# A change to a kernel

A Trainium2 kernel in raw Bass. Each change is traced through the code before it is run; then its result is given, and at the end why.

## The inputs

From the reference program:

~~~python
kernel_name = 'mk_metaformer_d1_conv_nhwc512_r2_6e2c9d'
~~~

The reference program's inputs, by name, type and shape:

~~~text
x: float32 [8, 48, 48, 256]
L0_conv_W_in: float32 [256, 1024]
L0_conv_conv_k: float32 [3, 3, 1, 512]
L0_conv_W_xproj: float32 [512, 40]
L0_conv_W_dt: float32 [8, 512]
L0_conv_b_dt: float32 [512]
L0_conv_A_log: float32 [16]
L0_conv_Dskip: float32 [512]
L0_conv_W_dtN: float32 [512, 16]
L0_conv_b_dtN: float32 [16]
L0_conv_ln_g: float32 [512]
L0_conv_ln_b: float32 [512]
L0_conv_W_out: float32 [512, 256]
L0_conv_b_out: float32 [256]
~~~

## The kernel

This version passes the check below. Parts that the changes do not touch are left out, as marked.

~~~python
from contextlib import ExitStack
import concourse.bass as bass
from concourse import mybir
F32 = mybir.dt.float32
I32 = mybir.dt.int32
ALU = mybir.AluOpType
ACT = mybir.ActivationFunctionType
AX_X = mybir.AxisListType.X
P = 128
IMAGES, SIDE, DM = 8, 48, 256
DI, NS, DTR = 512, 16, 8
NC = DI // P
KM = DM // P
ROWS = 8
TOK = ROWS * SIDE
KT = TOK // P
TPB = SIDE // ROWS
TILES = IMAGES * TPB
BLOCKS = DI // 32
POOL_Q = 3
QS = 4
NG = 4
STEPS = NG * QS
RING = 4
XH_TILES = 3
XLN_TILES = 3
SEM_DMA = 16
B_ROW, C_ROW = 32, 64
XP_ROWS = 96
class Tile:
    def __init__(self, b, s):
        self.b, self.s = b, s
        self.idx = b * TPB + s
        self.half = b * (TPB // 2) + s // 2
    def at(self, n):
        return Tile(self.b, self.s + n)
    def exists(self):
        return not isinstance(self.b, int) or 0 <= self.idx < TILES
    def after(self, n):
        return not isinstance(self.b, int) or self.idx >= n
    def first_of_image(self):
        return self.s % TPB == 0
    def last_of_image(self):
        return self.s % TPB == TPB - 1
# ... lines 45 to 63 left out
def build(nc, x, W_in, conv_k, W_xproj, W_dt, b_dt, A_log, Dskip, W_dtN, b_dtN, ln_g, ln_b, W_out, b_out, out):
    x_tiles = x.rearrange("b (s r) w m -> (b s) (r w) m", r=ROWS).rearrange("i (k p) m -> i p k m", p=P)
    out_tiles = out.rearrange("b (s r) w m -> (b s) (r w) m", r=ROWS).rearrange("i (k p) m -> i p k m", p=P)
    with ExitStack() as ctx:
        def sb(name, shape, dt=F32):
            return ctx.enter_context(nc.sbuf_tensor(name, shape, dt))
        def pb(name):
            return ctx.enter_context(nc.psum_tensor(name, [P, 512], F32))
        def sem(name):
            return ctx.enter_context(nc.semaphore(name))
        win = sb("win", [P, KM, 2 * DI])
        wout = sb("wout", [P, NC, DM])
        wxp = sb("wxp", [P, NG, XP_ROWS])
        wdt = sb("wdt", [DTR + 1, DI])
        wdtn = sb("wdtn", [P, NG, B_ROW + NS])
        taps = sb("taps", [P, 3, BLOCKS])
        conv_w = sb("conv_w", [P, 3, BLOCKS, 32])
        ident = sb("ident", [P, P])
        mean_w = sb("mean_w", [P, P])
        nsum = sb("nsum", [P, 32])
# ... lines 84 to 89 left out
        a4 = sb("a4", [P, QS])
        bout = sb("bout", [1, DM])
        ones_row = sb("ones_row", [1, P])
        one_c = sb("one_c", [P, 1])
# ... lines 94 to 97 left out
        score16 = sb("score16", [P, 16])
        xin = sb("xin", [P, KT, DM])
        st1 = sb("st1", [P, KT, 6])
        wait_pad1 = sb("wait_pad1", [P, 1])
# ... lines 102 to 122 left out
        sz = sb("sz", [P, NG, TOK])
        res = sb("res", [P, KT, DM])
        st2 = sb("st2", [P, KT, 6])
        mv2 = sb("mv2", [P, KT, 2])
        rs2 = sb("rs2", [P, KT])
# ... lines 128 to 146 left out
        ps_dt = ps_d + ps_c
        ps_out = [ps_w[1], ps_w[0], ps_d[1]]
        bounce = nc.dram_tensor("bounce", [2, 2, NS, TOK], F32, kind="Internal").ap()
        weights_in = sem("weights_in")
# ... lines 151 to 204 left out
        gated = sem("gated")
        out_done = sem("out_done")
        res_loaded = sem("res_loaded")
        res_added = sem("res_added")
        ln2_stat = sem("ln2_stat")
        ln2_var = sem("ln2_var")
        ln2_log = sem("ln2_log")
        ln2_rstd = sem("ln2_rstd")
# ... lines 213 to 216 left out
        WEIGHT_DMAS = 3 + 4 * 3 + NG + 1 + NC + 2 + 2 * 4 + 3
        block = ctx.enter_context(nc.Block())
        @block.sync
        def _(sp):
            def load(dst, src):
                sp.dma_start(dst, src, allow_slow_non_contiguous=True).then_inc(weights_in, SEM_DMA)
            def load_weights():
                for y in range(3):
# ... lines 225 to 251 left out
            def load_stack(t, g):
                buf = g % 2
                newest = t.at(1) if t.at(1).exists() else t
                if g == 0:
                    sp.wait_ge(xh_ready, newest.idx * NC + NC)
                if g > 1:
                    sp.wait_ge(conv_done, t.idx * NG + g - 1)
                for quad, dst_row, src_row, rows in stack_parts(t):
                    dst = xh4[32 * quad:32 * quad + 32, buf, :, dst_row:dst_row + rows, :]
                    src = zero_row[:] if src_row is None else xh[32 * g:32 * g + 32, :, src_row:src_row + rows, :]
                    sp.dma_start(dst, src).then_inc(xh4_loaded[buf], SEM_DMA)
            def load_x(t):
                if t.after(1):
                    sp.wait_ge(xt_done, t.idx * KM)
                sp.dma_start(xin[:], x_tiles[t.idx]).then_inc(xin_loaded, SEM_DMA)
# ... lines 267 to 284 left out
            def load_states(t):
# ... lines 286 to 288 left out
                if t.after(2):
                    sp.wait_ge(u_ready, t.at(-1).idx * STEPS)
                    sp.wait_ge(pool_u_ready, t.at(-1).idx * STEPS)
                    sp.wait_ge(g_ready, t.at(-1).idx * STEPS)
                    full = t.half * (4 * SEM_DMA)
                    sp.wait_ge(db4_loaded[par], full)
# ... lines 295 to 304 left out
            def load_residual(t):
                if t.after(1):
                    sp.wait_ge(out_stored, t.idx * SEM_DMA)
                sp.dma_start(res[:], x_tiles[t.idx]).then_inc(res_loaded, SEM_DMA)
            def store(t):
                sp.wait_ge(final_ready, t.idx + 1)
                sp.dma_start(out_tiles[t.idx], res[:]).then_inc(out_stored, SEM_DMA)
            def body(b):
                for s in range(TPB):
                    i = Tile(b, s)
                    load_group(i, 1)
                    if i.at(3).exists():
                        load_x(i.at(3))
                    if i.at(1).exists():
                        for g in range(NG):
                            load_stack(i.at(1), g)
                    load_group(i, 2)
                    load_group(i, 3)
                    if i.at(-2).exists():
                        store(i.at(-2))
                    if i.at(-1).exists():
                        load_residual(i.at(-1))
                    if i.at(1).exists():
                        load_group(i.at(1), 0)
                        load_states(i.at(1))
            load_x(Tile(0, 0))
            sp.dma_start(win[:], W_in.rearrange("(k p) n -> p k n", p=P)).then_inc(win_in, SEM_DMA)
# ... lines 332 to 349 left out
        def _(pe):
            def transpose_x(t, ps_free):
                pe.wait_ge(xln_ready, t.idx + 1)
                for m in range(KM):
                    ps_free(m)
                    for k in range(KT):
                        mm = pe.transpose(ps_c[m][:, k * P:(k + 1) * P], xin[:, k, m * P:(m + 1) * P], ident[:])
                    mm.then_inc(xt_done, 1)
            def project(t, c):
                if c == 0:
                    pe.wait_ge(xlnT_ready, t.idx * KM + KM)
                if c >= 2:
                    pe.wait_ge(xh_ready, t.idx * NC + c - 1)
                for m in range(KM):
                    mm = pe.matmul(ps_c[c % 2][:, 0:TOK], win[:, m, c * P:(c + 1) * P], xlnT[:, t.s % XLN_TILES, m, :],
                                   start=m == 0, stop=m == KM - 1)
                mm.then_inc(proj_done, 1)
            def conv(t, g, newest):
                if g < 2:
                    pe.wait_ge(xh_ready, newest.idx * NC + g + 3)
                else:
                    pe.wait_ge(xc_ready, t.idx * NG + g - 1)
                pe.wait_ge(xh4_loaded[g % 2], t.idx * (8 * SEM_DMA) + (g // 2 + 1) * 4 * SEM_DMA)
                for dx in range(3):
                    for c in range(NC):
                        mm = pe.matmul(ps_c[g % 2][32 * c:32 * c + 32, 0:TOK], conv_w[:, dx, NG * c + g, :],
                                       xh4[:, g % 2, c, :, dx:dx + SIDE], start=dx == 0, stop=dx == 2,
                                       skip_group_check=True)
                mm.then_inc(conv_done, 1)
            def x_project(t):
                pe.wait_ge(xc_ready, t.idx * NG + NG)
                if t.after(2):
                    pe.wait_ge(centred, t.idx - 1)
                for g in range(NG):
                    mm = pe.matmul(ps_w[0][0:XP_ROWS, 0:TOK], wxp[:, g, :], xc[:, t.s % 2, g, :],
                                   start=g == 0, stop=g == NG - 1)
                mm.then_inc(xproj_done, 1)
            def dt_project(t):
                pe.wait_ge(xp_ready, t.idx + 1)
                if t.after(1):
                    pe.wait_ge(db_ready, t.idx)
                if t.after(3):
                    pe.wait_ge(res_added, t.idx * KT - 2 * KT)
                for g in range(NG):
                    pe.matmul(ps_dt[g][:, 0:TOK], wdt[:, g * P:(g + 1) * P], xp[0:DTR + 1, :],
                              start=True, stop=True).then_inc(dtp_done, 1)
            def dtn_project(t):
                pe.wait_ge(dt_ready, t.idx * NG + NG)
                for g in range(NG):
                    mm = pe.matmul(ps_d[0][0:B_ROW + NS, 0:TOK], wdtn[:, g, :], dt[:, g, :],
                                   start=g == 0, stop=g == NG - 1)
                mm.then_inc(dtn_done, 1)
            def sum_states(i, st):
                g, q = st // QS, st % QS
                bank = ps_y[g % 2]
                if q == 0:
                    if i.after(1) or g > 1:
                        pe.wait_ge(y_ready, i.idx * NG + g - 1)
                    pe.wait_ge(x4_loaded[g % 2], i.idx * (8 * SEM_DMA) + (g // 2 + 1) * 4 * SEM_DMA)
                    for c in range(NC):
                        mm = pe.matmul(bank[32 * c:32 * c + 32, 0:TOK], skip_w[:, g, c, :], x4[:, g % 2, c, :],
                                       start=True, stop=False, skip_group_check=True)
                    mm.then_inc(skip_added, QS)
                pe.wait_ge(g_ready, i.idx * STEPS + st + 1)
                for c in range(NC):
                    mm = pe.matmul(bank[32 * c:32 * c + 32, 0:TOK], nsum[:], uhg[:, st % RING, c, :],
                                   start=False, stop=q == QS - 1, skip_group_check=True)
                mm.then_inc(g_used, 1)
            def y_mean(t):
                pe.wait_ge(y_ready, t.idx * NG + NG)
                pe.wait_ge(sz_ready, t.idx * NG + NG)
                if t.after(1):
                    pe.wait_ge(res_added, t.idx * KT - KT + 2)
                for g in range(NG):
                    mm = pe.matmul(ps_w[0][:, 0:TOK], mean_w[:], y[:, t.s % 2, g, :], start=g == 0, stop=g == NG - 1)
                mm.then_inc(mean_done, 1)
            def y_var(t, lo, hi):
                if lo == 0:
                    pe.wait_ge(sz_ready, t.idx * NG + 3)
                    if t.after(1):
                        pe.wait_ge(res_added, t.idx * KT - KT + 1)
                for g in range(lo, hi):
                    pe.wait_ge(squared, t.idx * NG + g + 1)
                    pe.matmul(ps_w[1][:, 0:TOK], mean_w[:], sq[:, g, :],
                              start=g == 0, stop=g == NG - 1).then_inc(sq_used, 1)
            def z_project(t, g):
                bank = ps_w[1 - g % 2]
                if g == 0:
                    pe.wait_ge(xlnT_ready, t.idx * KM + KM)
                    if t.after(1):
                        pe.wait_ge(rstd_ready, t.idx)
                elif g == 1:
                    if t.at(1).exists():
                        pe.wait_ge(xp_ready, t.idx + 2)
                    if t.after(1):
# ... lines 445 to 447 left out
                for m in range(KM):
                    mm = pe.matmul(bank[:, 0:TOK], win[:, m, DI + g * P:DI + (g + 1) * P],
                                   xlnT[:, t.s % XLN_TILES, m, :], start=m == 0, stop=m == KM - 1)
                mm.then_inc(z_done, 1)
            def out_project(t, k):
                nxt = t.at(1)
                if k == 0:
                    pe.wait_ge(gated, t.idx * NG + NG)
                    pe.wait_ge(rstd_ready, t.idx + 1)
                    if nxt.exists():
                        pe.wait_ge(sz_ready, nxt.idx * NG + 3)
                elif k == 1:
                    pe.wait_ge(centred, t.idx + 1)
                    if nxt.exists():
                        pe.wait_ge(sz_ready, nxt.idx * NG + 4)
                else:
                    if t.after(1):
                        pe.wait_ge(res_added, t.idx * KT)
                    if nxt.at(1).exists():
                        pe.wait_ge(dt_ready, nxt.idx * NG + NG + 2)
                for g in range(NG):
                    pe.matmul(ps_out[k][:, 0:DM], y[:, t.s % 2, g, k * P:(k + 1) * P], wout[:, g, :],
                              start=g == 0, stop=False)
                pe.matmul(ps_out[k][:, 0:DM], ones_row[:], bout[:], start=False, stop=True).then_inc(out_done, 1)
            def body(b):
                for s in range(TPB):
                    i = Tile(b, s)
                    prev, nxt, ahead = i.at(-1), i.at(1), i.at(3)
                    for st in range(STEPS):
                        if nxt.exists():
                            if st == 7:
                                x_project(nxt)
                            if st == 8:
                                dt_project(nxt)
                        if st == 10:
                            z_project(i, 0)
                            z_project(i, 1)
                        if prev.exists() and st == 14:
                            out_project(prev, 0)
                            out_project(prev, 1)
                        if ahead.exists() and st == 15:
                            project(ahead, 2)
                            project(ahead, 3)
                        if st >= 2:
                            sum_states(i, st - 2)
                        elif prev.exists():
                            sum_states(prev, st + STEPS - 2)
                        if nxt.exists():
                            if 1 <= st <= NG:
                                conv(nxt, st - 1, nxt.at(1) if nxt.at(1).exists() else nxt)
                            if st == 12:
                                dtn_project(nxt)
                        if ahead.exists() and st == 12:
                            transpose_x(ahead, lambda m: pe.wait_ge(dt_ready, nxt.idx * NG + 3 + m))
                        if st == 11:
                            z_project(i, 2)
                            z_project(i, 3)
                        if prev.exists():
                            if st == 2:
                                y_mean(prev)
                            if st == 5:
                                y_var(prev, 0, NG)
                            if st == 14:
                                out_project(prev, 2)
                        if ahead.exists() and st == 13:
                            project(ahead, 0)
                            project(ahead, 1)
            def start_tile(t, ps_free):
                transpose_x(t, ps_free)
                for c in range(NC):
                    project(t, c)
# ... lines 519 to 535 left out
            body(IMAGES - 1)
            last = Tile(IMAGES - 1, TPB - 1)
            sum_states(last, STEPS - 2)
            sum_states(last, STEPS - 1)
            y_mean(last)
            y_var(last, 0, NG)
            for k in range(KT):
                out_project(last, k)
        @block.scalar
        def _(act):
            def decay(i, st):
                g, q = st // QS, st % QS
                if q == 0:
                    act.wait_ge(dt4_loaded[g % 2], i.idx * (8 * SEM_DMA) + (g // 2 + 1) * 4 * SEM_DMA)
                if i.after(1) or st > 1:
                    act.wait_ge(h_ready, i.idx * STEPS + st - 1)
                act.activation(a[:, st % 2], dt4[:, g % 2], ACT.Exp, scale=a4[:, q:q + 1]).then_inc(a_ready, 1)
            def ln1_log_var(t):
                act.wait_ge(ln1_var, t.idx + 1)
                if t.after(1):
                    act.wait_ge(xln_ready, t.idx)
                act.activation(rs1[:], mv1[:, :, 1], ACT.Ln, bias=eps1[:]).then_inc(ln1_log, 1)
            def ln1_scale(t):
                act.wait_ge(ln1_log, t.idx + 1)
                act.activation(rs1[:], rs1[:], ACT.Exp, scale=-0.5).then_inc(ln1_rstd, 1)
            def ln2_scale(t):
                act.wait_ge(ln2_var, t.idx + 1)
                if t.after(1):
                    act.wait_ge(final_ready, t.idx)
                act.activation(rs2[:], mv2[:, :, 1], ACT.Ln, bias=eps2[:]).then_inc(ln2_log, 1)
                act.wait_ge(ln2_log, t.idx + 1)
                act.activation(rs2[:], rs2[:], ACT.Exp, scale=-0.5).then_inc(ln2_rstd, 1)
            def copy_xlnT(t):
                for m in range(KM):
                    act.wait_ge(xt_done, t.idx * KM + m + 1)
                    if t.after(3) and m == 0:
                        act.wait_ge(z_done, t.idx * NG - 2 * NG)
                    act.activation(xlnT[:, t.s % XLN_TILES, m, :], ps_c[m][:, 0:TOK], ACT.Copy).then_inc(xlnT_ready, 1)
            def copy_xh(t, c):
                act.wait_ge(proj_done, t.idx * NC + c + 1)
                if t.after(3) and c == 0:
                    for n in range(2):
                        act.wait_ge(xh4_loaded[n], t.idx * (8 * SEM_DMA) - 8 * SEM_DMA)
                slot = t.s % XH_TILES
                act.activation(xh[:, c, slot * ROWS:(slot + 1) * ROWS, 1:1 + SIDE],
                               ps_c[c % 2][:, 0:TOK].rearrange("p (r w) -> p r w", r=ROWS), ACT.Copy) \
                   .then_inc(xh_ready, 1)
            def copy_xc(t, g):
                act.wait_ge(conv_done, t.idx * NG + g + 1)
                if t.after(2) and g == 0:
                    for n in range(2):
                        act.wait_ge(x4_loaded[n], t.idx * (8 * SEM_DMA) - 8 * SEM_DMA)
                act.activation(xc[:, t.s % 2, g, :], ps_c[g % 2][:, 0:TOK], ACT.Copy).then_inc(xc_ready, 1)
            def copy_xp(t):
                act.wait_ge(xproj_done, t.idx + 1)
                if t.after(1):
                    act.wait_ge(dtp_done, t.idx * NC)
                    act.wait_ge(db_ready, t.idx)
                    act.wait_ge(bounced, t.idx * (2 * SEM_DMA))
                act.activation(xp[:], ps_w[0][0:XP_ROWS, 0:TOK], ACT.Identity, bias=xp_one[:]).then_inc(xp_ready, 1)
            def softplus_abs(t, g):
                act.wait_ge(dtp_done, t.idx * NG + g + 1)
                if t.after(1) and g == 0:
                    for n in range(2):
                        act.wait_ge(dt4_loaded[n], t.idx * (8 * SEM_DMA))
                    act.wait_ge(dtn_done, t.idx)
                act.activation(dt[:, g, :], ps_dt[g][:, 0:TOK], ACT.Abs).then_inc(sp_abs, 1)
            def softplus_exp(t, g):
                act.wait_ge(sp_abs, t.idx * NG + g + 1)
                act.activation(dt[:, g, :], dt[:, g, :], ACT.Exp, scale=-1.0).then_inc(sp_exp, 1)
            def softplus_log(t, g):
                act.wait_ge(sp_exp, t.idx * NG + g + 1)
                act.activation(dt[:, g, :], dt[:, g, :], ACT.Ln, bias=one_c[:]).then_inc(sp_log, 1)
            def copy_y(i, g):
                act.wait_ge(g_used, i.idx * STEPS + QS * (g + 1))
                if i.after(2) and g == 0:
                    act.wait_ge(out_done, i.idx * KT - KT)
                act.activation(y[:, i.s % 2, g, :], ps_y[g % 2][:, 0:TOK], ACT.Copy).then_inc(y_ready, 1)
            def square(t, g):
                if g == 0:
                    act.wait_ge(centred, t.idx + 1)
                    if t.after(1):
                        act.wait_ge(sq_used, t.idx * NG)
                act.activation(sq[:, g, :], y[:, t.s % 2, g, :], ACT.Square).then_inc(squared, 1)
            def y_log_var(t):
                act.wait_ge(sq_used, t.idx * NG + NG)
                if t.after(1):
                    act.wait_ge(normed, t.idx * NG)
                act.activation(rstd[:], ps_w[1][:, 0:TOK], ACT.Ln, bias=eps2[:]).then_inc(var_log, 1)
            def y_scale(t):
                act.wait_ge(var_log, t.idx + 1)
                act.activation(rstd[:], rstd[:], ACT.Exp, scale=-0.5).then_inc(rstd_ready, 1)
            def gate(t, g):
                if t.after(1) and g == 0:
                    act.wait_ge(gated, t.idx * NG)
                act.wait_ge(z_done, t.idx * NG + g + 1)
                act.activation(sz[:, g, :], ps_w[1 - g % 2][:, 0:TOK], ACT.Silu).then_inc(sz_ready, 1)
            def body(b):
                for s in range(TPB):
                    i = Tile(b, s)
                    prev, nxt, ahead = i.at(-1), i.at(1), i.at(3)
                    for st in range(STEPS):
                        decay(i, st)
                        if st == 0 and i.after(1) and i.at(2).exists():
                            copy_xh(i.at(2), 2)
                            copy_xh(i.at(2), 3)
                        if nxt.exists():
                            if 3 <= st < 3 + NG:
                                copy_xc(nxt, st - 3)
                            if st == 8:
                                copy_xp(nxt)
                        if prev.exists():
                            if st == 1 and i.after(2):
                                ln2_scale(i.at(-2))
                            if st == 2:
                                copy_y(prev, 3)
                            if st == 5:
                                for g in range(NG):
                                    square(prev, g)
                            if st == 7:
                                y_log_var(prev)
                                y_scale(prev)
                        if st in (6, 10, 14):
                            copy_y(i, (st - 6) // 4)
                        if st == 9 and nxt.exists():
                            for g in range(NG):
                                softplus_abs(nxt, g)
                            for g in range(NG):
                                softplus_exp(nxt, g)
                        if st == 10:
                            if nxt.exists():
                                for g in range(NG):
                                    softplus_log(nxt, g)
                            if ahead.exists():
                                ln1_log_var(ahead)
                                ln1_scale(ahead)
                        if st == 11:
                            gate(i, 0)
                            gate(i, 1)
                        if st == 12:
                            gate(i, 2)
                            gate(i, 3)
                        if ahead.exists():
                            if st == 13:
                                copy_xlnT(ahead)
                            if st == 15:
                                copy_xh(ahead, 0)
                                copy_xh(ahead, 1)
            def ln1(t):
                ln1_log_var(t)
                ln1_scale(t)
            def copy_tile(t):
                copy_xlnT(t)
                for c in range(NC):
                    copy_xh(t, c)
# ... lines 691 to 697 left out
            act.activation(a4[:], a4[:], ACT.Exp).then_inc(a_exp, 1)
            t = Tile(0, 0)
            for g in range(NG):
                copy_xc(t, g)
            act.wait_ge(nsum_set, 7)
            copy_xp(t)
            for g in range(NG):
                softplus_abs(t, g)
            for g in range(NG):
                softplus_exp(t, g)
            for g in range(NG):
                softplus_log(t, g)
            ln1(Tile(0, 2))
            copy_tile(Tile(0, 2))
            act.wait_ge(masks_set, 2)
            body(0)
            with act.Fori(1, IMAGES - 1) as b:
                body(b)
            body(IMAGES - 1)
            last = Tile(IMAGES - 1, TPB - 1)
            ln2_scale(last.at(-1))
            copy_y(last, 3)
            for g in range(NG):
                square(last, g)
            y_log_var(last)
            y_scale(last)
            ln2_scale(last)
        FFN = 14
        @block.vector
        def _(dve):
            def step_input(i, st):
                g, q = st // QS, st % QS
                if q == 0:
                    dve.wait_ge(x4_loaded[g % 2], i.idx * (8 * SEM_DMA) + (g // 2 + 1) * 4 * SEM_DMA)
                if st == 0:
                    dve.wait_ge(db4_loaded[i.s % 2], i.half * (4 * SEM_DMA) + 4 * SEM_DMA)
                if i.after(1) or st >= RING:
                    dve.wait_ge(g_used, i.idx * STEPS + st - RING + 1)
                dve.tensor_tensor(uhg[:, st % RING], x4[:, g % 2],
                                  db4[:, i.s % 2, q:q + 1, :].broadcast_to([P, NC, TOK]), ALU.mult) \
                   .then_inc(u_ready, 2 if q == POOL_Q - 1 else 1)
            def recur(i, st):
                g, q = st // QS, st % QS
                if q == POOL_Q:
                    dve.wait_ge(pool_u_ready, i.idx * STEPS + QS * (g + 1))
                else:
                    dve.wait_ge(u_ready, i.idx * STEPS + st + (2 if q == POOL_Q - 1 else 1))
                dve.wait_ge(a_ready, i.idx * STEPS + st + 1)
                if not i.first_of_image():
                    dve.wait_ge(carry_saved, i.idx * STEPS - STEPS + st + 1)
                for c in range(NC):
                    h0 = 0.0 if i.first_of_image() else carry[:, st, c:c + 1]
                    ins = dve.tensor_tensor_scan(uhg[:, st % RING, c, :], a[:, st % 2, c, :], uhg[:, st % RING, c, :],
                                                 h0, ALU.mult, ALU.add)
                ins.then_inc(h_ready, 1)
            def ln1_stats(t):
                dve.wait_ge(xin_loaded, t.idx * SEM_DMA + SEM_DMA)
                for k in range(KT):
                    ins = dve.bn_stats(st1[:, k, :], xin[:, k, :])
                ins.then_inc(ln1_stat, 1)
            def ln1_aggregate(t):
                dve.wait_ge(ln1_stat, t.idx + 1)
                dve.memset(wait_pad1[:], 0.0)
                for k in range(KT):
                    ins = dve.bn_aggr(mv1[:, k, :], st1[:, k, :])
                ins.then_inc(ln1_var, 1)
            def ln1_apply(t):
                dve.wait_ge(ln1_var, t.idx + 1)
                dve.wait_ge(ln1_rstd, t.idx + 1)
                for k in range(KT):
                    ins = dve.tensor_scalar(xin[:, k, :], xin[:, k, :], mv1[:, k, 0:1], rs1[:, k:k + 1],
                                            ALU.subtract, ALU.mult)
                ins.then_inc(xln_ready, 1)
            def finish_dt(t, g):
                dve.wait_ge(sp_log, t.idx * NG + g + 1)
                dve.scalar_tensor_tensor(dt[:, g, :], ps_dt[g][:, 0:TOK], 0.0, dt[:, g, :],
                                         ALU.max, ALU.add).then_inc(dt_ready, 1)
            def make_db(t):
                dve.wait_ge(dtn_done, t.idx + 1)
                dve.wait_ge(xp_ready, t.idx + 1)
                if t.after(1):
                    dve.wait_ge(bounced, t.idx * (2 * SEM_DMA))
                rows = slice(B_ROW, B_ROW + NS)
                dve.scalar_tensor_tensor(dbt[rows, :], ps_d[0][rows, 0:TOK], bdtn[rows, :], xp[rows, :],
                                         ALU.add, ALU.mult).then_inc(db_ready, 1)
            def centre(t):
                dve.wait_ge(mean_done, t.idx + 1)
                ys = y[:, t.s % 2]
                mean = ps_w[0][:, 0:TOK].unsqueeze(1).broadcast_to([P, NG, TOK])
                dve.tensor_tensor(ys, ys, mean, ALU.subtract).then_inc(centred, 1)
            def norm(t, g):
                if g == 0:
                    dve.wait_ge(rstd_ready, t.idx + 1)
                    dve.wait_ge(centred, t.idx + 1)
                ys = y[:, t.s % 2, g, :]
                dve.scalar_tensor_tensor(ys, ys, gam[:, g:g + 1], rstd[:], ALU.mult, ALU.mult).then_inc(normed, 1)
            def gate_y(t, g):
                dve.wait_ge(normed, t.idx * NG + g + 1)
                dve.wait_ge(sz_ready, t.idx * NG + g + 1)
                ys = y[:, t.s % 2, g, :]
                dve.scalar_tensor_tensor(ys, ys, bet[:, g:g + 1], sz[:, g, :], ALU.add, ALU.mult).then_inc(gated, 1)
            def add_residual(t, k):
                if k == 0:
                    dve.wait_ge(res_loaded, t.idx * SEM_DMA + SEM_DMA)
                dve.wait_ge(out_done, t.idx * KT + k + 1)
                dve.tensor_tensor(res[:, k, :], res[:, k, :], ps_out[k][:, 0:DM], ALU.add).then_inc(res_added, 1)
            def ln2_stats(t):
                dve.wait_ge(res_added, t.idx * KT + KT)
                for k in range(KT):
                    ins = dve.bn_stats(st2[:, k, :], res[:, k, :])
                ins.then_inc(ln2_stat, 1)
            def ln2_aggregate(t):
                dve.wait_ge(ln2_stat, t.idx + 1)
                dve.memset(wait_pad2[:], 0.0)
                for k in range(KT):
                    ins = dve.bn_aggr(mv2[:, k, :], st2[:, k, :])
                ins.then_inc(ln2_var, 1)
            def ffn_stage(t, n):
                if n == 0:
                    dve.wait_ge(ln2_rstd, t.idx + 1)
                    dve.wait_ge(ln2_var, t.idx + 1)
                else:
                    dve.wait_ge(ffn, t.idx * FFN + n)
                if n == 0:
                    for k in range(KT):
                        dve.tensor_scalar(hot[:, k, :], res[:, k, 0:64], mv2[:, k, 0:1], rs2[:, k:k + 1],
                                          ALU.subtract, ALU.mult)
                    dve.tensor_scalar(sc1[:], rs2[:], 1.0, None, ALU.add)
                    ins = dve.tensor_tensor(sc2[:], rs2[:], mv2[:, :, 0], ALU.mult)
                elif n == 1:
                    for k in range(KT):
                        dve.tensor_scalar(res[:, k, :], res[:, k, :], sc1[:, k:k + 1], sc2[:, k:k + 1],
                                          ALU.mult, ALU.subtract)
                    ins = dve.tensor_scalar(hot[:], hot[:], 0.5, None, ALU.is_gt)
                elif n == 2:
                    for w in range(3):
                        dve.tensor_tensor(score[:, :, w, :], hot[:, :, 32 + 8 * w:48 + 8 * w],
                                          score16[:].unsqueeze(1).broadcast_to([P, KT, 16]), ALU.mult)
                    ins = dve.tensor_tensor(amp[:], hot[:, :, 39], hot[:, :, 40], ALU.max)
                elif n == 3:
                    dve.scalar_tensor_tensor(amp[:], amp[:], 2.0, hot[:, :, 0], ALU.mult, ALU.mult)
                    ins = dve.tensor_reduce(best[:], score[:], AX_X, ALU.max)
                elif n == 4:
                    ins = dve.tensor_scalar(found[:], best[:], 0.0, None, ALU.is_gt)
                elif n == 5:
                    ins = dve.tensor_scalar(best[:], best[:], -1.0, 16.0, ALU.mult, ALU.add)
                elif n == 6:
                    ins = dve.tensor_tensor(nib[:], best[:], found[:], ALU.mult)
                elif n == 7:
                    ins = dve.scalar_tensor_tensor(val[:], nib[:, :, 1], 16.0, nib[:, :, 0], ALU.mult, ALU.add)
                elif n == 8:
                    dve.tensor_tensor(shl[:], val[:], nib[:, :, 2], ALU.logical_shift_left)
                    ins = dve.tensor_tensor(shr[:], val[:], nib[:, :, 2], ALU.logical_shift_right)
                elif n == 9:
                    ins = dve.tensor_single_scalar(shl[:], shl[:], 255, ALU.bitwise_and)
                elif n == 10:
                    ins = dve.tensor_tensor(dif[:], shl[:], shr[:], ALU.subtract)
                elif n == 11:
                    ins = dve.tensor_tensor(dif[:], dif[:], hot[:, :, 39], ALU.mult)
                elif n == 12:
                    ins = dve.tensor_tensor(resi[:], dif[:], shr[:], ALU.add)
                elif n == 13:
                    dve.tensor_single_scalar(rnib[:, :, 0], resi[:], 15, ALU.bitwise_and)
                    ins = dve.tensor_single_scalar(rnib[:, :, 1], resi[:], 4, ALU.logical_shift_right)
                ins.then_inc(ffn, 1)
            def ffn_mark(t):
                dve.wait_ge(ffn, t.idx * FFN + FFN)
                for w in range(2):
                    ins = dve.tensor_tensor(hots[:, :, w, :], rnib[:, :, w:w + 1].broadcast_to([P, KT, 16]),
                                            idx16[:].unsqueeze(1).broadcast_to([P, KT, 16]), ALU.is_equal)
                ins.then_inc(marked, 1)
            def ffn_weigh(t):
                dve.wait_ge(marked, t.idx * 3 + 1)
                for w in range(2):
                    ins = dve.tensor_tensor(hots[:, :, w, :], hots[:, :, w, :],
                                            amp[:].unsqueeze(2).broadcast_to([P, KT, 16]), ALU.mult)
                ins.then_inc(marked, 1)
            def ffn_add_low(t):
                dve.wait_ge(marked, t.idx * 3 + 2)
                dve.tensor_tensor(res[:, :, 64:80], res[:, :, 64:80], hots[:, :, 0, :], ALU.add).then_inc(marked, 1)
            def ffn_add_high(t):
                dve.wait_ge(marked, t.idx * 3 + 3)
                dve.tensor_tensor(res[:, :, 72:88], res[:, :, 72:88], hots[:, :, 1, :], ALU.add) \
                   .then_inc(final_ready, 1)
            def body(b):
                for s in range(TPB):
                    i = Tile(b, s)
                    before, prev, nxt, ahead = i.at(-2), i.at(-1), i.at(1), i.at(3)
                    for st in range(STEPS):
                        if st + 1 < STEPS and (st + 1) % QS != POOL_Q:
                            step_input(i, st + 1)
                        if before.exists():
                            if 2 <= st < 9:
                                ffn_stage(before, 2 * st - 4)
                            if st == 9:
                                ffn_mark(before)
                            if st == 10:
                                ffn_add_low(before)
                        if prev.exists():
                            if st == 4:
                                centre(prev)
                            if st == 8:
                                for g in range(NG):
                                    norm(prev, g)
                            if st == 10:
                                for g in range(NG):
                                    gate_y(prev, g)
                            if st == 15:
                                add_residual(prev, 0)
                                add_residual(prev, 1)
                        if nxt.exists():
                            if st == 11:
                                for g in range(NG):
                                    finish_dt(nxt, g)
                            if st == 13:
                                make_db(nxt)
                        if ahead.exists():
                            if st == 6:
                                ln1_stats(ahead)
                            if st == 7:
                                ln1_aggregate(ahead)
                        recur(i, st)
                        if before.exists():
                            if 2 <= st < 9:
                                ffn_stage(before, 2 * st - 3)
                            if st == 9:
                                ffn_weigh(before)
                            if st == 10:
                                ffn_add_high(before)
                        if ahead.exists() and st == 10:
                            ln1_apply(ahead)
                        if prev.exists() and st == 15:
                            add_residual(prev, 2)
                            ln2_stats(prev)
                            ln2_aggregate(prev)
                    if nxt.exists():
                        step_input(nxt, 0)
            def finish(t):
                for n in range(FFN):
                    ffn_stage(t, n)
                ffn_mark(t)
                ffn_weigh(t)
                ffn_add_low(t)
                ffn_add_high(t)
            dve.memset(wxp[:], 0.0).then_inc(zeros_set, 1)
            dve.memset(wdtn[:], 0.0).then_inc(zeros_set, 1)
            dve.memset(zero_row[:], 0.0)
            dve.memset(taps[96:P], 0.0).then_inc(zeros_set, 1)
            dve.memset(xh4[96:P], 0.0)
            dve.memset(xh[:, :, :, 0:1], 0.0)
            dve.memset(xh[:, :, :, SIDE + 1:SIDE + 2], 0.0).then_inc(pads_set, 1)
            dve.memset(mean_w[:], 1.0 / DI)
            dve.memset(ones_row[:], 1.0)
            dve.memset(one_c[:], 1.0)
            dve.memset(eps1[:], 1e-6)
# ... lines 953 to 964 left out
                for c in range(NC):
                    ins = dve.tensor_scalar(skip_w[:, g, c, :], nsum[:], dskip4[:, g, c:c + 1], 0.25,
                                            ALU.mult, ALU.mult)
            ins.then_inc(masks_set, 1)
            dve.wait_ge(a_exp, 1)
            dve.tensor_scalar(a4[:], a4[:], -1.0, None, ALU.mult).then_inc(masks_set, 1)
            dve.wait_ge(idx_set, 2)
            ln1_stats(Tile(0, 2))
            ln1_aggregate(Tile(0, 2))
            t = Tile(0, 0)
            for g in range(NG):
                finish_dt(t, g)
            ln1_apply(Tile(0, 2))
            make_db(t)
            step_input(t, 0)
            body(0)
            with dve.Fori(1, IMAGES - 1) as b:
                body(b)
            body(IMAGES - 1)
            last = Tile(IMAGES - 1, TPB - 1)
            finish(last.at(-1))
            centre(last)
            for g in range(NG):
                norm(last, g)
            for g in range(NG):
                gate_y(last, g)
            for k in range(KT):
                add_residual(last, k)
            ln2_stats(last)
            ln2_aggregate(last)
            finish(last)
        @block.gpsimd
        def _(pool):
            def weigh(i, st):
                q = st % QS
                pool.wait_ge(h_ready, i.idx * STEPS + st + 1)
                if st == 0:
                    pool.wait_ge(c4_loaded[i.s % 2], i.half * (4 * SEM_DMA) + 4 * SEM_DMA)
                slot = uhg[:, st % RING]
                pool.tensor_tensor(carry[:, st, :], slot[:, :, TOK - 1], one_nc[:], ALU.mult).then_inc(carry_saved, 1)
                pool.wait_ge(carry_saved, i.idx * STEPS + st + 1)
                pool.tensor_tensor(slot, slot, c4[:, i.s % 2, q:q + 1, :].broadcast_to([P, NC, TOK]), ALU.mult) \
                    .then_inc(g_ready, 1)
            def pool_input(i, g):
                st = QS * g + POOL_Q
                pool.wait_ge(x4_loaded[g % 2], i.idx * (8 * SEM_DMA) + (g // 2 + 1) * 4 * SEM_DMA)
                pool.wait_ge(db4_loaded[i.s % 2], i.half * (4 * SEM_DMA) + 4 * SEM_DMA)
                if i.after(1) or st >= RING:
                    pool.wait_ge(g_used, i.idx * STEPS + st - RING + 1)
                pool.tensor_tensor(uhg[:, st % RING], x4[:, g % 2],
                                   db4[:, i.s % 2, POOL_Q:POOL_Q + 1, :].broadcast_to([P, NC, TOK]), ALU.mult) \
                    .then_inc(pool_u_ready, QS)
            def body(b):
                for s in range(TPB):
                    for st in range(STEPS):
                        if st % QS == POOL_Q - 2:
                            pool_input(Tile(b, s), st // QS)
                        weigh(Tile(b, s), st)
            pool.memset(one_nc[:], 1.0)
            pool.memset(ident[:], 0.0).then_inc(ident_set, 1)
            pool.wait_ge(ident_set, 1)
            pool.affine_select(out=ident[:], in_=ident[:], compare_op=ALU.not_equal, fill=1.0, base=0,
                               pattern=[[-1, P]], channel_multiplier=1).then_inc(ident_set, 1)
            pool.memset(nsum[:], 0.0).then_inc(nsum_set, 1)
# ... lines 1029 to 1036 left out
            pool.iota(idx16[:], pattern=[[1, 16]], base=0, channel_multiplier=0,
                      allow_small_or_imprecise_dtypes=True).then_inc(idx_set, 1)
            pool.iota(score16[:], pattern=[[-1, 16]], base=16, channel_multiplier=0,
                      allow_small_or_imprecise_dtypes=True).then_inc(idx_set, 1)
            body(0)
            with pool.Fori(1, IMAGES - 1) as b:
                body(b)
            body(IMAGES - 1)
_INS = ['x', 'L0_conv_W_in', 'L0_conv_conv_k', 'L0_conv_W_xproj', 'L0_conv_W_dt', 'L0_conv_b_dt', 'L0_conv_A_log',
        'L0_conv_Dskip', 'L0_conv_W_dtN', 'L0_conv_b_dtN', 'L0_conv_ln_g', 'L0_conv_ln_b', 'L0_conv_W_out',
        'L0_conv_b_out']
_OUTS = [((IMAGES, SIDE, SIDE, DM), 'float32')]
def kernel(**inputs):
# ... lines 1050 to 1052 left out
    from concourse.bass_utils import run_bass_kernel_spmd as _run
    nc = _bacc.Bacc("TRN2", target_bir_lowering=False, num_devices=1)
    arrays, args = {}, []
    for name in _INS:
        a = _np.ascontiguousarray(inputs[name])
        arrays[f"in_{name}_dram"] = a
        args.append(nc.dram_tensor(f"in_{name}_dram", a.shape, _mybir.dt.from_np(a.dtype), kind="ExternalInput").ap())
    for i, (shape, dtype) in enumerate(_OUTS):
        dt = _mybir.dt.from_np(_np.dtype(dtype))
        args.append(nc.dram_tensor(f"out_{i}_dram", shape, dt, kind="ExternalOutput").ap())
# ... lines 1063 to 1067 left out
~~~

## The check

Each version is built for the chip and then run in the instruction-level simulator with its race detector on. The run must end, and the outputs must be finite and agree with the reference within bounds. A version can fail by a data race, a semaphore race, a deadlock, NaN or inf, wrong values, a read of memory that it has not written, or a refusal by the build. The simulator fills memory that was never written with NaN and refuses most reads of bytes that still belong to an earlier tile.

## Change 1, to the kernel above

~~~diff
--- before.py
+++ after.py
@@ -390,6 +390,7 @@
                     pe.wait_ge(db_ready, t.idx)
                 if t.after(3):
                     pe.wait_ge(res_added, t.idx * KT - 2 * KT)
+                    pe.wait_ge(ln2_stat, t.idx - 2)
                 for g in range(NG):
                     pe.matmul(ps_dt[g][:, 0:TOK], wdt[:, g * P:(g + 1) * P], xp[0:DTR + 1, :],
                               start=True, stop=True).then_inc(dtp_done, 1)
@@ -420,6 +421,7 @@
                 pe.wait_ge(sz_ready, t.idx * NG + NG)
                 if t.after(1):
                     pe.wait_ge(res_added, t.idx * KT - KT + 2)
+                    pe.wait_ge(ln2_stat, t.idx)
                 for g in range(NG):
                     mm = pe.matmul(ps_w[0][:, 0:TOK], mean_w[:], y[:, t.s % 2, g, :], start=g == 0, stop=g == NG - 1)
                 mm.then_inc(mean_done, 1)
@@ -465,9 +467,12 @@
                         pe.wait_ge(res_added, t.idx * KT)
                     if nxt.at(1).exists():
                         pe.wait_ge(dt_ready, nxt.idx * NG + NG + 2)
+                if k == 0:
+                    pe.wait_ge(res_loaded, t.idx * SEM_DMA + SEM_DMA)
+                pe.matmul(ps_out[k][:, 0:DM], ident[:], res[:, k, :], start=True, stop=False)
                 for g in range(NG):
                     pe.matmul(ps_out[k][:, 0:DM], y[:, t.s % 2, g, k * P:(k + 1) * P], wout[:, g, :],
-                              start=g == 0, stop=False)
+                              start=False, stop=False)
                 pe.matmul(ps_out[k][:, 0:DM], ones_row[:], bout[:], start=False, stop=True).then_inc(out_done, 1)
             def body(b):
                 for s in range(TPB):
@@ -558,6 +563,10 @@
             def ln1_scale(t):
                 act.wait_ge(ln1_log, t.idx + 1)
                 act.activation(rs1[:], rs1[:], ACT.Exp, scale=-0.5).then_inc(ln1_rstd, 1)
+            def copy_res(t):
+                for k in range(KT):
+                    act.wait_ge(out_done, t.idx * KT + k + 1)
+                    act.activation(res[:, k, :], ps_out[k][:, 0:DM], ACT.Copy).then_inc(res_added, 1)
             def ln2_scale(t):
                 act.wait_ge(ln2_var, t.idx + 1)
                 if t.after(1):
@@ -639,6 +648,8 @@
                         if st == 0 and i.after(1) and i.at(2).exists():
                             copy_xh(i.at(2), 2)
                             copy_xh(i.at(2), 3)
+                        if st == 0 and i.at(-2).exists():
+                            copy_res(i.at(-2))
                         if nxt.exists():
                             if 3 <= st < 3 + NG:
                                 copy_xc(nxt, st - 3)
@@ -715,12 +726,14 @@
                 body(b)
             body(IMAGES - 1)
             last = Tile(IMAGES - 1, TPB - 1)
+            copy_res(last.at(-1))
             ln2_scale(last.at(-1))
             copy_y(last, 3)
             for g in range(NG):
                 square(last, g)
             y_log_var(last)
             y_scale(last)
+            copy_res(last)
             ln2_scale(last)
         FFN = 14
         @block.vector
@@ -796,15 +809,12 @@
                 dve.wait_ge(sz_ready, t.idx * NG + g + 1)
                 ys = y[:, t.s % 2, g, :]
                 dve.scalar_tensor_tensor(ys, ys, bet[:, g:g + 1], sz[:, g, :], ALU.add, ALU.mult).then_inc(gated, 1)
-            def add_residual(t, k):
-                if k == 0:
-                    dve.wait_ge(res_loaded, t.idx * SEM_DMA + SEM_DMA)
-                dve.wait_ge(out_done, t.idx * KT + k + 1)
-                dve.tensor_tensor(res[:, k, :], res[:, k, :], ps_out[k][:, 0:DM], ALU.add).then_inc(res_added, 1)
             def ln2_stats(t):
-                dve.wait_ge(res_added, t.idx * KT + KT)
+                dve.wait_ge(out_done, t.idx * KT + KT)
+                if t.after(1):
+                    dve.wait_ge(ln2_var, t.idx)
                 for k in range(KT):
-                    ins = dve.bn_stats(st2[:, k, :], res[:, k, :])
+                    ins = dve.bn_stats(st2[:, k, :], ps_out[k][:, 0:DM])
                 ins.then_inc(ln2_stat, 1)
             def ln2_aggregate(t):
                 dve.wait_ge(ln2_stat, t.idx + 1)
@@ -814,6 +824,7 @@
                 ins.then_inc(ln2_var, 1)
             def ffn_stage(t, n):
                 if n == 0:
+                    dve.wait_ge(res_added, t.idx * KT + KT)
                     dve.wait_ge(ln2_rstd, t.idx + 1)
                     dve.wait_ge(ln2_var, t.idx + 1)
                 else:
@@ -887,11 +898,11 @@
                         if st + 1 < STEPS and (st + 1) % QS != POOL_Q:
                             step_input(i, st + 1)
                         if before.exists():
-                            if 2 <= st < 9:
-                                ffn_stage(before, 2 * st - 4)
-                            if st == 9:
+                            if 3 <= st < 10:
+                                ffn_stage(before, 2 * st - 6)
+                            if st == 10:
                                 ffn_mark(before)
-                            if st == 10:
+                            if st == 11:
                                 ffn_add_low(before)
                         if prev.exists():
                             if st == 4:
@@ -902,9 +913,6 @@
                             if st == 10:
                                 for g in range(NG):
                                     gate_y(prev, g)
-                            if st == 15:
-                                add_residual(prev, 0)
-                                add_residual(prev, 1)
                         if nxt.exists():
                             if st == 11:
                                 for g in range(NG):
@@ -918,16 +926,15 @@
                                 ln1_aggregate(ahead)
                         recur(i, st)
                         if before.exists():
-                            if 2 <= st < 9:
-                                ffn_stage(before, 2 * st - 3)
-                            if st == 9:
+                            if 3 <= st < 10:
+                                ffn_stage(before, 2 * st - 5)
+                            if st == 10:
                                 ffn_weigh(before)
-                            if st == 10:
+                            if st == 11:
                                 ffn_add_high(before)
                         if ahead.exists() and st == 10:
                             ln1_apply(ahead)
                         if prev.exists() and st == 15:
-                            add_residual(prev, 2)
                             ln2_stats(prev)
                             ln2_aggregate(prev)
                     if nxt.exists():
@@ -988,8 +995,6 @@
                 norm(last, g)
             for g in range(NG):
                 gate_y(last, g)
-            for k in range(KT):
-                add_residual(last, k)
             ln2_stats(last)
             ln2_aggregate(last)
             finish(last)
~~~

### Trace

1. Hunks in order.
- `dt_project`: new wait `ln2_stat >= t.idx - 2`, guarding `ps_d[1]`.
- `y_mean`: new wait `ln2_stat >= t.idx`, guarding `ps_w`.
- `out_project`: waits on `res_loaded`; an `ident` x `res[:, k, :]` matmul opens the group and the `y` matmuls use `start=False`.
- ACT: new `copy_res` moves `ps_out[k]` to `res` and increments `res_added`; called at st 0 for tile i-2, and twice in the tail.
- DVE: `add_residual` is gone; `ln2_stats` reads `ps_out[k]`, waits on `out_done` and the old `ln2_var`.
- `ffn_stage` 0 waits on `res_added`; FFN calls move one step later.

2. Is the new matmul legal, and does it compute the residual? `ident` is [128,128] F32 and `res[:, k, :]` is [128,256] F32, both in SBUF. Output `ps_out[k][:, 0:DM]` is 1 KiB per partition, inside one bank. `ident.T @ res` is the residual block. `start=True` clears the bits and overwrites; four `y` matmuls with `start=False` and the bias matmul accumulate over the same columns. No other group opens in that bank between them, since these are consecutive PE instructions. `ident` was already used by `transpose_x` on PE. The sum differs only in rounding order.

3. Is `res` loaded before PE reads it? `if k == 0: pe.wait_ge(res_loaded, t.idx * SEM_DMA + SEM_DMA)`: tile 0 waits for 16, tile 1 for 32, tile 47 for 768. `load_residual` issues one DMA per tile, and tile t+1's load waits on `out_stored`, so loads of two tiles are never in flight together. The later k blocks are covered by the same wait.

4. Who may touch `res` when ACT writes it? `act.wait_ge(out_done, t.idx * KT + k + 1)` covers PE's read of block k, because the increment is on the last matmul of the group and matmuls complete in order. The load precedes it through PE's wait. DVE's first read is `ffn_stage(…, 0)`, after `res_added >= 3t+3`. DVE's writes precede `final_ready`, then the store, then the next load. `hot`, `sc1` and `sc2` keep their DVE chain. The path closes with `sp.wait_ge(out_stored, t.idx * SEM_DMA)`.

5. Count `res_added`. Only ACT increments it now, three per tile in k order. At body i=2, `copy_res(0)` gives 1, 2, 3. `y_mean(1)` waits for 3-3+2=2, meaning banks `ps_w[1]` and `ps_w[0]` are copied. `y_var(1)` waits for 1. `dt_project(3)` at st 8 waits for 9-6=3, which covers `ps_d[1]`. `out_project(1,2)` waits for 3. In a middle body i=20, `copy_res(18)` reaches 57; `y_mean(19)` waits for 56 and `dt_project(21)` for 57. All match.

6. Is DVE's new PSUM read protected from PE's next write? For i=2, `y_mean(1)` waits for `ln2_stat >= 1`, so `ln2_stats(0)` is finished before `ps_w[0]` is written; `y_var` and `z_project` come later in PE order. `dt_project(3)` waits for `ln2_stat >= 1`, protecting `ps_d[1]`. `out_project(1,2)` follows both. For tiles below 3 there was no earlier output group in `ps_d[1]`: `out_project(0,2)` comes at body 1 st 14, after `dt_project(2)` at st 8. The last `y_mean(47)` waits for 47, supplied by `ln2_stats(46)` in body 47. Lines 445 to 447 of `z_project` are left out, but PE has already passed these waits.

7. Can the moved operations deadlock? PE at body i st 14 now waits for `res_loaded` of i-1, so SP must pass `store(i-2)`, so DVE must finish `ffn_add_high(i-2)` at st 11. DVE through st 11 needs `g_used` only up to `step_input(i, 12)`, count 16i+9, given by `sum_states(i, 8)` at PE st 10. It needs `copy_res(i-2)` from ACT st 0 and `ln2_scale(i-2)` from ACT st 1. ACT st 0 needs `out_done` for i-2, from PE body i-1 st 14, and `project(i+2, 2..3)` from PE st 15 of that body. None depends on PE body i st 14. `load_group` is partly left out, but its calls before `store` are in the same place as before.

8. Follow the boundary the other way. `y_mean(i-1)` at PE body i st 2 waits for ACT st 0 and DVE body i-1 st 15. DVE st 15 waits for `out_done` k=2, which needs `dt_ready` of the next tile at DVE st 11, already passed. `step_input(nxt, 0)` waits for 16i+13, supplied by `sum_states(i, 12)` at PE st 14. No cycle. ACT `ln2_scale(i-2)` waits for `final_ready` i-2, from DVE body i-1.

9. Tail. ACT does `copy_res(46)`, `ln2_scale(46)`, then `copy_y(47,3)`. DVE `finish(46)` uses these, raising `final_ready` to 47. PE `y_mean(47)` waits for `res_added >= 47*3-3+2 = 140`; `copy_res(46)` gives 141. `out_project(47,0)` needs `gated` and the last load, both after `finish(46)`. Then `copy_res(47)` gives 144 and `ffn_stage(47,0)` waits for 144. SP's tail is left out, so its order cannot be read.

10. Do the statistics scratch buffers hold? `ln2_stats(t)` waits for `ln2_var >= t`, so the last aggregate finished reading `st2`. `ln2_aggregate` overwrites `mv2` after stage 0 of the former tile waited on `ln2_rstd`, hence after ACT's read. FFN trips st 3 to 9 give n = 0..13, each once; mark and weigh at 10, adds at 11, so the `ffn` count stays 14 per tile.

11. Are `copy_res` and `ln2_stats` ordered against each other? Both read `ps_out[k]`, both wait on `out_done`. Before `copy_res(i-2)`, `decay(i, 0)` waits for `h_ready >= 16i-1`, which is `recur(i-1, 14)`, while the stats follow `recur(i-1, 15)`. Nothing separates the two reads. The Trainium skill's PSUM page says ScalarE and VectorE reads in one bank and quadrant at once collide on hardware, reads included. This stays an open hazard.

12. Would that meet in time? In the tail ACT copies k=0 and k=1 as soon as each group ends, while DVE waits for all three and starts at k=0; ACT is then at k=2, so the banks tend to differ. In the steady state, ACT first runs the long `decay(i, 0)` and two `copy_xh`, while DVE runs four scans and then the stats; overlap in one bank is possible but not certain. As data, two reads cannot change a value; only a check on bank timing would object.

13. Weighing. Values, counts, waits and progress close. The riskiest new access is DVE's `bn_stats` on `ps_out[k]`: against PE it is closed by `pe.wait_ge(ln2_stat, t.idx)`; against ACT's read of the same bank it is not closed, and a bank conflict is the one possible failure. With no conflicting write, the forecast leans to a pass, with that reservation.

Verdict before the run: it passes the check (chance of passing: 62 in 100).

### Result

The version failed with a data race.

~~~text
PsumBankConflict: PSUM bank conflict (core 0): Activation READ(ps_w1) and the earlier DVE READ(ps_w1) both use PSUM bank 7, partitions 0-31, and nothing orders them: the earlier instruction is DVE instruction #259 and engine Activation is only synchronized with DVE instructions through #254.
Prior Instruction I-10473 : DVE BNStats wait:S[out_done]>=3 out=[dt.float32@st2_set:[[18, 128], [1, 6]]] in=[dt.float32@ps_w1_set:[[512, 128], [1, 256]]] 
Current Instruction I-7400 : ACT Activation wait:S[out_done]>=1 out=[dt.float32@res_set:[[768, 128], [1, 256]]] in=[dt.float32@ps_w1_set:[[512, 128], [1, 256]], 0, 1, 0] func=ActivationFunctionType.Copy  update:S[res_added]++1
~~~

## Trying a fix

Step 11 found it: `copy_res(0)`, Activation's read at `out_done` >= 1, meets DVE's `bn_stats` #259 in `ps_w1`, bank 7, with synchronization only through #254, `recur(1, 14)`'s last scan. All three blocks need ACT ordered behind `ln2_stats`; one `ln2_stat` wait supplies that.

~~~diff
--- before.py
+++ after.py
@@ -565,4 +565,5 @@
                 act.activation(rs1[:], rs1[:], ACT.Exp, scale=-0.5).then_inc(ln1_rstd, 1)
             def copy_res(t):
+                act.wait_ge(ln2_stat, t.idx + 1)
                 for k in range(KT):
                     act.wait_ge(out_done, t.idx * KT + k + 1)
~~~

`ln2_stat` rises once per tile on the last `bn_stats`, so `t.idx + 1` orders all three reads before ACT's copies, in the tail too. The risk is a cycle: `ln2_stats(i-2)` closes DVE body i-1 and needs PE step 14 and ACT's earlier decays, nothing behind `copy_res(i-2)`. In the tail, `copy_res(47)` follows `y_scale(47)`, which DVE needs first. A fault hidden behind the first report remains possible. Chance of passing: 88 in 100.

The patched version passed the check.

The run confirms that one wait orders the three copies behind `ln2_stats` and adds no deadlock; the patched version was not run on a chip. The patch cures the fault and keeps the change. It gives up the overlap of ACT's copies with `bn_stats` on other banks. The forecast's "closes DVE body i-1" is inexact: `ln2_aggregate` and `step_input(nxt, 0)` follow. The try's "nothing behind `copy_res(i-2)`" also rests on SP's waits, and those of `load_group` are in left-out lines, so only the passing run shows that no cycle runs through them.

## Why change 1 failed

The message sets the rule: two engines' accesses to one PSUM bank and partitions need an order, reads included. In the passing kernel only DVE's `add_residual` read the output sums in `ps_out`, and `ln2_stats` read `res`.

On a chip (not run), the PSUM page measured ScalarE and VectorE reads of one bank and quadrant colliding, with error status 1004 and mostly wrong data. Harm follows whenever the two reads overlap in time.

The trace in hindsight. Step 11 had the fault: "Nothing separates the two reads". Step 12 then set it aside by durations: "the banks tend to differ" and "overlap in one bank is possible but not certain". The detector does not need actual overlap; it objects that "nothing orders them", which step 11 had already shown.

Step 12's "two reads cannot change a value" is false by the PSUM page that step 11 relied on, which says colliding readers mostly get wrong data. Step 13's "no conflicting write" repeats the error, since that page needs no write. The unordered pair in one bank should have turned the forecast to a failure.

The recounts of `res_added`, `g_used` and the FFN trips in steps 5, 7, 8 and 10 hold against the printed code. The patched version passed with those counts unchanged.

To carry over. When a change gives a PSUM bank a second reader on another engine in the same 32-partition quadrant, look for a wait, or a chain of waits, that orders the two readers against each other, because a shared wait on PE's semaphore does not. Do not settle it by estimated durations or because both accesses are reads.
